# A change to a kernel

A Trainium2 kernel in raw Bass. Each change is traced through the code before it is run; then its result is given, and at the end why.

## The inputs

From the reference program:

~~~python
kernel_name = 'mk_perceiver_d1_seqx_r4_75c85e'
~~~

The reference program's inputs, by name, type and shape:

~~~text
x: float32 [2, 64, 256]
ctx_1024: float32 [2, 1024, 256]
L0_xattn_Wq: float32 [256, 256]
L0_xattn_Wk: float32 [256, 256]
L0_xattn_Wv: float32 [256, 256]
L0_xattn_gru_wih: float32 [768, 256]
L0_xattn_gru_whh: float32 [768, 256]
L0_xattn_gru_bih: float32 [768]
L0_xattn_gru_bhh: float32 [768]
L0_xattn_slot_norm_w: float32 [256]
L0_xattn_input_norm_w: float32 [256]
L0_ffn_Wg: float32 [256, 8]
L0_ffn_bg: float32 [8]
L0_ffn_W1: float32 [8, 256, 1024]
L0_ffn_b1: float32 [8, 1024]
L0_ffn_W2: float32 [8, 1024, 256]
L0_ffn_b2: float32 [8, 256]
L0_ffn_gamma: float32 [256]
L0_ffn_beta: float32 [256]
~~~

## The kernel

This version passes the check below.

~~~python
from contextlib import ExitStack
import concourse.bass as bass
from concourse import mybir
F32 = mybir.dt.float32
U32 = mybir.dt.uint32
ALU = mybir.AluOpType
ACT = mybir.ActivationFunctionType
AX_X = mybir.AxisListType.X
P = 128
PI = 3.1415927410125732
class Steps:
    def __init__(self, sem):
        self.sem, self.base, self.local, self.turn, self.per_turn = sem, 0, 0, None, 0
    def after(self, instruction):
        instruction.then_inc(self.sem, 1)
        self.local += 1
        return self.local
    def count(self, local):
        if self.turn is None:
            return self.base + local
        return self.turn * self.per_turn + (self.base + local)
    def enter(self, turn, per_turn):
        self.base, self.local, self.turn, self.per_turn = self.base + self.local, 0, turn, per_turn
    def leave(self, turns):
        assert self.local == self.per_turn, (self.local, self.per_turn)
        self.base, self.local, self.turn = self.base + turns * self.per_turn, 0, None
def perceiver_layer(nc, x, ctx, attn_w, gru_w, expert_w, cols, rows, b2, out):
    B, M, D = ctx.shape
    T = x.shape[0]
    K = T // B
    C = D // P
    E = expert_w.shape[0]
    MT = M // P
    FC = (expert_w.shape[2] // (2 * C)) // P
    FF = FC * P
    G = 3 * C
    TURNS = 3
    HEADS = 16
    DK = D // HEADS
    RMS_EPS, SUM_EPS, LN_EPS, GATE_EPS = 1e-6, 1e-6, 1e-5, 1e-8
    SCALE = float(D) ** -0.5
    assert T == P and B == 2 and C == 2 and MT == 8
    W_SLOT, W_IN = 0, C
    B_IH = 2 * C
    B_HH = B_IH + G
    B1 = B_HH + G
    WG = B1 + E * FC
    NCOLS = WG + C * E
    R_BG, R_GAMMA, R_BETA = 0, E, D + E
    NROWS = 2 * D + E
    assert cols.shape[1] == NCOLS and rows.shape[1] == NROWS
    with ExitStack() as stack:
        def sb(name, shape, dt=F32):
            return stack.enter_context(nc.sbuf_tensor(name, shape, dt))
        def sem(name):
            return stack.enter_context(nc.semaphore(name))
        bank = [None] * 8
        scores_ps = stack.enter_context(nc.psum_tensor("scores_ps", [P, MT, B, T], F32))
        gates_ps = stack.enter_context(nc.psum_tensor("gates_ps", [P, 4 * C, T], F32))
        for i in range(4):
            bank[i] = scores_ps[:, i * MT // 4:(i + 1) * MT // 4, :, :].rearrange("p t b k -> p (t b k)")
        for i in range(2):
            bank[4 + i] = gates_ps[:, i * 2 * C:(i + 1) * 2 * C, :].rearrange("p g k -> p (g k)")
        for i in (6, 7):
            bank[i] = stack.enter_context(nc.psum_tensor(f"bank{i}", [P, 512], F32))[:, :]
        def inside(area):
            at = [0]
            def place(shape):
                n = 1
                for k in shape[1:]:
                    n *= k
                assert at[0] + n <= area.shape[1]
                view = area[:, at[0]:at[0] + n]
                at[0] += n
                if len(shape) == 3:
                    view = view.rearrange("p (a b) -> p a b", a=shape[1])
                return view
            return place
        w1w2 = sb("w1w2", [P, E, 2 * C * FF])
        ctx_n = sb("ctx_n", [P, B, MT, D + 1])
        ctx_t = sb("ctx_t", [P, C, B * M])
        aw = sb("aw", [P, 3, C, D])
        gw = sb("gw", [P, 2, C, G * P])
        w_qk = sb("w_qk", [P, C, D])
        w_vi = sb("w_vi", [P, C, G * P])
        colv = sb("colv", [P, NCOLS])
        rowv = sb("rowv", [P, NROWS])
        b2s = sb("b2s", [E, D])
        xs = sb("xs", [P, D])
        xn = sb("xn", [P, D])
        ident = sb("ident", [P, P])
        ones = sb("ones", [P, P])
        same_slot = sb("same_slot", [P, P])
        slots = sb("slots", [P, C, T])
        attn = sb("attn", [P, MT, B, K])
        s_copy = sb("s_copy", [P, 2, MT // 4 * P])
        neg_max = sb("neg_max", [P, MT, B])
        den = sb("den", [P, MT, B])
        loop_tile = inside(aw[:, :, :, :].rearrange("p w c d -> p (w c d)"))
        sq = loop_tile([P, C, T])
        q_t = loop_tile([P, C, T])
        rz = loop_tile([P, 2 * C, T])
        hh = loop_tile([P, C, T])
        half_slots = loop_tile([P, C, T])
        rh = sb("rh", [P, C, T])
        nn = sb("nn", [P, C, T])
        u_n = sb("u_n", [P, D])
        u_t = sb("u_t", [P, C, T])
        rms = sb("rms", [P, T])
        rrms = sb("rrms", [P, T])
        c_inv = sb("c_inv", [P, 1])
        b_rz = sb("b_rz", [P, 2 * C])
        b_hn = sb("b_hn", [P, C])
        ms = sb("ms", [P, B, MT])
        rms_ctx = sb("rms_ctx", [P, B, MT])
        r_ctx = sb("r_ctx", [P, B, MT])
        st6 = sb("st6", [P, 6])
        mv = sb("mv", [P, 2])
        dev = sb("dev", [P, 1])
        eps = sb("eps", [P, 3])
        rstd = sb("rstd", [P, 1])
        later = inside(ctx_t[:, :, :].rearrange("p c m -> p (c m)"))
        x1 = later([P, D])
        red = later([P, DK])
        mean_h = later([P, 1])
        m_t = sb("m_t", [DK, P])
        ang = later([P, K])
        mixw = later([P, K])
        row_sum = sb("row_sum", [P, 1])
        row_inv = sb("row_inv", [P, 1])
        x2 = later([P, D])
        xf_t = later([P, C, T])
        gl = later([P, E])
        g8 = later([P, 8])
        gneg = later([P, 1])
        gsum = later([P, 1])
        ginv = later([P, 1])
        gtop = later([P, 8])
        gix = sb("gix", [P, 8], U32)
        gixf = later([P, 8])
        iota = sb("iota", [P, E])
        pick = later([P, 2, E])
        cw = later([P, E])
        cw_t = sb("cw_t", [E, P])
        h_t = later([P, 4, T])
        acc = later([P, D])
        fin = later([P, D])
        x_in, cols_in, rows_in, b2_in = sem("x_in"), sem("cols_in"), sem("rows_in"), sem("b2_in")
        wqk_in, wv_in, wih_in, whh_in = sem("wqk_in"), sem("wv_in"), sem("wih_in"), sem("whh_in")
        ctx_in = [[sem(f"ctx_in{b}_{h}") for h in range(2)] for b in range(B)]
        expert_in = [sem(f"expert_in{e}") for e in range(E)]
        out_done = sem("out_done")
        pool_step, consts_ready = sem("pool_step"), sem("consts_ready")
        vec_step = sem("vec_step")
        ln_ready = sem("ln_ready")
        eps_ready = sem("eps_ready")
        var_ready = sem("var_ready")
        dev_ready = sem("dev_ready")
        x1_ready = sem("x1_ready")
        x1n_ready = sem("x1n_ready")
        ctx_sq = sem("ctx_sq")
        ctx_sq_vec = sem("ctx_sq_vec")
        ctx_rms = sem("ctx_rms")
        r_ready = sem("r_ready")
        ctx_n_act, ctx_n_vec = sem("ctx_n_act"), sem("ctx_n_vec")
        pair_t = sem("pair_t")
        pair_act, pair_vec = sem("pair_act"), sem("pair_vec")
        x_t = sem("x_t")
        w_qk_done, w_vi_done = sem("w_qk_done"), sem("w_vi_done")
        w_qk_out = sem("w_qk_out")
        w_vi_vec, w_vi_act = sem("w_vi_vec"), sem("w_vi_act")
        slots_ready = sem("slots_ready")
        sq_ready = sem("sq_ready")
        ssq_ready = sem("ssq_ready")
        rms_ready = sem("rms_ready")
        q_raw = sem("q_raw")
        gh_ready = sem("gh_ready")
        q_ready = sem("q_ready")
        s_rows_ready = sem("s_rows_ready")
        s_copied = sem("s_copied")
        scores_ready = sem("scores_ready")
        max_ready = sem("max_ready")
        exp_ready = sem("exp_ready")
        attn_ready = sem("attn_ready")
        u_raw = sem("u_raw")
        u_n_ready = sem("u_n_ready")
        u_turned = sem("u_turned")
        u_ready = sem("u_ready")
        r_done, z_done = sem("r_done"), sem("z_done")
        xn_done = sem("xn_done")
        r_gate = sem("r_gate")
        z_gate = sem("z_gate")
        n_pre = sem("n_pre")
        n_ready = sem("n_ready")
        slots_back = sem("slots_back")
        red_ready, m_raw, m_ready, ang_raw = sem("red_ready"), sem("m_raw"), sem("m_ready"), sem("ang_raw")
        ang_ready, sin_ready, sin2_ready, mix_exp = (
            sem("ang_ready"), sem("sin_ready"), sem("sin2_ready"), sem("mix_exp"))
        mixed = sem("mixed")
        xf_ready = sem("xf_ready")
        gate_raw, gate_ready, gate_exp, cw_ready, cw_turned, cw_t_ready, bias2 = (
            sem("gate_raw"), sem("gate_ready"), sem("gate_exp"), sem("cw_ready"), sem("cw_turned"),
            sem("cw_t_ready"), sem("bias2"))
        hidden, gelu_done, down_done, y_ready, y_folded = (
            sem("hidden"), sem("gelu_done"), sem("down_done"), sem("y_ready"), sem("y_folded"))
        fin_ready = sem("fin_ready")
        r_ps = bank[6][:, 0:C * T].rearrange("p (c k) -> p c k", c=C)
        q_ps = bank[6][:, C * T:2 * C * T].rearrange("p (c k) -> p c k", c=C)
        z_ps = gates_ps[:, 0:C, :]
        hn_ps = gates_ps[:, 2 * C:3 * C, :]
        xn_ps = [gates_ps[:, 3 * C, :], q_ps[:, 0, :]]
        u_ps = bank[7][:, 0:D + 1]
        ut_ps = [bank[3 - c][:, 0:T] for c in range(C)]
        ssq_ps = bank[7][:, 512 - T:512]
        xf_ps = [bank[7][:, 0:T], bank[4][:, 0:T]]
        gate_ps = bank[5][:, 0:E]
        GROUPS = 4
        GT = MT // GROUPS
        def group(tile, g):
            return tile[:, g * GT:(g + 1) * GT]
        def s_rows(g):
            return bank[g % 2][:, 0:GT * P]
        def s_turned(g):
            return bank[(2 + g) % 4][:, 0:GT * T].rearrange("p (t b k) -> p t b k", t=GT, b=B)
        pair_banks = [4, 5, 7]
        PAIRS = B * MT // 2
        def context_tile(b, t):
            return ctx_n[:, b, t, 0:D].rearrange("p (c m) -> p c m", c=C)
        def squares_at(b, t):
            o = (b * MT + t) * P
            return ctx_t[:, :, o:o + P]
        def pair_act_count(j):
            return j // 2 + 1
        def pair_vec_count(j):
            return (j + 1) // 2
        def combined(i):
            return ((bank[2 * i], slice(0, 512)), (bank[2 * i + 1][:, 0:G * P - 512], slice(512, G * P)))
        block = stack.enter_context(nc.Block())
        @block.sync
        def _(sp):
            sp.dma_start(xs[:, :], x[:, :]).then_inc(x_in, 16)
            sp.dma_start(colv[:, :], cols[:, :]).then_inc(cols_in, 16)
            sp.dma_start(aw[:, 0:2, :, :], attn_w[:, 0:2, :, :]).then_inc(wqk_in, 16)
            def load_context(b):
                src = ctx[b].rearrange("(p t) d -> p t d", t=MT)
                for h in range(2):
                    part = slice(h * MT // 2, (h + 1) * MT // 2)
                    sp.dma_start(ctx_n[:, b, part, 0:D], src[:, part, :]).then_inc(ctx_in[b][h], 16)
            load_context(0)
            sp.dma_start(aw[:, 2, :, :], attn_w[:, 2, :, :]).then_inc(wv_in, 16)
            sp.dma_start(gw[:, 0, :, :], gru_w[:, 0, :, :]).then_inc(wih_in, 16)
            load_context(1)
            sp.dma_start(gw[:, 1, :, :], gru_w[:, 1, :, :]).then_inc(whh_in, 16)
            sp.dma_start(rowv[:, :], rows.to_broadcast([P, NROWS])).then_inc(rows_in, 16)
            sp.dma_start(b2s[:, :], b2[:, :]).then_inc(b2_in, 16)
            for e in range(E):
                sp.dma_start(w1w2[:, e, :], expert_w[e]).then_inc(expert_in[e], 16)
            sp.wait_ge(fin_ready, 1)
            sp.dma_start(out[:, :], fin[:, :]).then_inc(out_done, 16)
            sp.wait_ge(out_done, 16)
        @block.gpsimd
        def _(pool):
            def diagonal(m, base):
                return pool.affine_select(out=m[:, :], in_=m[:, :], compare_op=ALU.not_equal, fill=1.0,
                                          base=base, pattern=[[-1, P]], channel_multiplier=1)
            pool.memset(eps[:, 0:1], RMS_EPS).then_inc(eps_ready, 1)
            pool.memset(eps[:, 1:2], LN_EPS).then_inc(eps_ready, 1)
            pool.memset(eps[:, 2:3], SUM_EPS / P).then_inc(eps_ready, 1)
            pool.memset(ident[:, :], 0.0).then_inc(pool_step, 1)
            pool.wait_ge(pool_step, 1)
            diagonal(ident, 0).then_inc(consts_ready, 1)
            pool.memset(ones[:, :], 1.0).then_inc(consts_ready, 1)
            pool.memset(ctx_n[:, :, :, D:D + 1], 1.0).then_inc(consts_ready, 1)
            pool.memset(same_slot[:, :], 0.0).then_inc(pool_step, 1)
            pool.wait_ge(pool_step, 2)
            for i, base in enumerate((0, K, -K)):
                diagonal(same_slot, base).then_inc(pool_step, 1)
                pool.wait_ge(pool_step, 3 + i)
            pool.iota(iota[:, :], pattern=[[1, E]], base=0, channel_multiplier=0,
                      allow_small_or_imprecise_dtypes=True).then_inc(consts_ready, 1)
        CONSTS = 4
        @block.scalar
        def _(act):
            def context_squares(b):
                for t in range(1, MT, 2):
                    act.wait_ge(ctx_in[b][t * 2 // MT], 16)
                    last = act.activation(squares_at(b, t), context_tile(b, t), ACT.Square,
                                          accum_out=ms[:, b, t:t + 1])
                last.then_inc(ctx_sq, 1)
            def context_scale(b):
                act.wait_ge(ctx_sq, b + 1)
                act.wait_ge(ctx_sq_vec, b + 1)
                act.activation(rms_ctx[:, b, :], ms[:, b, :], ACT.Sqrt, scale=1.0 / D, bias=eps[:, 0:1])\
                   .then_inc(ctx_rms, 1)
                act.wait_ge(r_ready, b + 1)
                for t in range(1, MT, 2):
                    act.activation(ctx_n[:, b, t, 0:D], ctx_n[:, b, t, 0:D], ACT.Copy,
                                   scale=r_ctx[:, b, t:t + 1]).then_inc(ctx_n_act, 1)
            def copy_pairs(b):
                for j in range(b * MT // 2, (b + 1) * MT // 2, 2):
                    act.wait_ge(pair_t, j + 1)
                    src = bank[pair_banks[j % 3]].rearrange("p (c m) -> p c m", c=C)
                    act.activation(ctx_t[:, :, j * 2 * P:(j + 1) * 2 * P], src, ACT.Copy).then_inc(pair_act, 1)
            def deviation(n):
                act.wait_ge(var_ready, n)
                act.activation(dev[:, :], mv[:, 1:2], ACT.Sqrt, bias=eps[:, 1:2]).then_inc(dev_ready, 1)
            act.wait_ge(eps_ready, 3)
            deviation(1)
            context_squares(0)
            context_scale(0)
            copy_pairs(0)
            context_squares(1)
            context_scale(1)
            act.wait_ge(w_vi_done, 1)
            act.wait_ge(cols_in, 16)
            for src, cols_of in combined(0):
                last = act.activation(w_vi[:, 0, cols_of], src, ACT.Copy, scale=colv[:, W_IN:W_IN + 1])
            last.then_inc(w_vi_act, 1)
            copy_pairs(1)
            def slots_rms(turn):
                act.wait_ge(ssq_ready, turn + 1)
                act.activation(rms[:, :], ssq_ps, ACT.Sqrt, scale=1.0 / D, bias=eps[:, 0:1]).then_inc(rms_ready, 1)
            def softmax_and_gates(turn):
                for g in range(GROUPS):
                    act.wait_ge(max_ready, turn * GROUPS + (g + 1))
                    for t in range(g * GT, (g + 1) * GT):
                        for b in range(B):
                            last = act.activation(attn[:, t, b, :], s_turned(g)[:, t - g * GT, b, :], ACT.Exp,
                                                  bias=neg_max[:, t, b:b + 1], accum_out=den[:, t, b:b + 1])
                        last.then_inc(exp_ready, 1)
                act.wait_ge(r_done, turn + 1)
                for c in range(C):
                    last = act.activation(rz[:, c, :], r_ps[:, c, :], ACT.Tanh, scale=0.5, bias=b_rz[:, c:c + 1])
                last.then_inc(r_gate, 1)
                act.wait_ge(z_done, turn + 1)
                for c in range(C):
                    act.activation(rz[:, C + c, :], z_ps[:, c, :], ACT.Tanh, scale=0.5,
                                   bias=b_rz[:, C + c:C + c + 1]).then_inc(z_gate, 1)
                for c in range(C):
                    act.wait_ge(n_pre, turn * C + (c + 1))
                    act.activation(nn[:, c, :], nn[:, c, :], ACT.Tanh,
                                   bias=colv[:, B_IH + 2 * C + c:B_IH + 2 * C + c + 1]).then_inc(n_ready, 1)
            slots_rms(0)
            with act.Fori(0, TURNS - 1) as turn:
                softmax_and_gates(turn)
                slots_rms(turn + 1)
            softmax_and_gates(TURNS - 1)
            deviation(2)
            act.wait_ge(ang_ready, 1)
            act.activation(ang[:, :], ang[:, :], ACT.Sin, scale=0.5).then_inc(sin_ready, 1)
            act.wait_ge(sin2_ready, 1)
            act.activation(mixw[:, :], mixw[:, :], ACT.Exp, accum_out=row_sum[:, 0:1]).then_inc(mix_exp, 1)
            deviation(3)
            act.wait_ge(gate_ready, 1)
            act.activation(gl[:, :], gate_ps, ACT.Exp, bias=gneg[:, 0:1], accum_out=gsum[:, 0:1])\
               .then_inc(gate_exp, 1)
            for n in range(E * FC):
                act.wait_ge(hidden, n + 1)
                if n >= 4:
                    act.wait_ge(down_done, n - 3)
                act.activation(h_t[:, n % 4, :], bank[n % 4][:, 0:T], ACT.Gelu,
                               bias=colv[:, B1 + n:B1 + n + 1]).then_inc(gelu_done, 1)
            deviation(4)
        @block.tensor
        def _(pe):
            pe.wait_ge(eps_ready, 3)
            pe.wait_ge(consts_ready, 3)
            pe.wait_ge(wqk_in, 16)
            for i in range(C):
                for c in range(C):
                    last = pe.matmul(bank[3][:, i * D:(i + 1) * D], aw[:, 0, c, i * P:(i + 1) * P],
                                     aw[:, 1, c, :], start=(c == 0), stop=(c == C - 1))
            last.then_inc(w_qk_done, 1)
            pe.wait_ge(ln_ready, 1)
            for c in range(C):
                last = pe.transpose(q_ps[:, c, :], xn[:, c * P:(c + 1) * P], ident[:, :])
            last.then_inc(x_t, 1)
            def turn_pair(j):
                b, t = divmod(2 * j, MT)
                pe.wait_ge(ctx_n_vec, b * MT // 2 + t // 2 + 1)
                pe.wait_ge(ctx_n_act, b * MT // 2 + t // 2 + 1)
                if j >= 3:
                    if (j - 3) % 2:
                        pe.wait_ge(pair_vec, pair_vec_count(j - 3))
                    else:
                        pe.wait_ge(pair_act, pair_act_count(j - 3))
                for c in range(C):
                    for k in range(2):
                        o = (2 * c + k) * P
                        last = pe.transpose(bank[pair_banks[j % 3]][:, o:o + P],
                                            ctx_n[:, b, t + k, c * P:(c + 1) * P], ident[:, :])
                last.then_inc(pair_t, 1)
            def combine(i):
                for dst, cols_of in combined(i):
                    for c in range(C):
                        last = pe.matmul(dst, aw[:, 2, c, i * P:(i + 1) * P], gw[:, 0, c, cols_of],
                                         start=(c == 0), stop=(c == C - 1))
                last.then_inc(w_vi_done, 1)
            for j in range(PAIRS // 2):
                turn_pair(j)
            pe.wait_ge(wv_in, 16)
            pe.wait_ge(wih_in, 16)
            combine(0)
            pe.wait_ge(w_qk_out, 1)
            combine(1)
            for j in range(PAIRS // 2, PAIRS):
                turn_pair(j)
            pe.wait_ge(whh_in, 16)
            with pe.Fori(0, TURNS) as turn:
                def hidden_gate(gate, dst, c):
                    for i in range(C):
                        g = gate * C + i
                        last = pe.matmul(dst[:, i, :], gw[:, 1, c, g * P:(g + 1) * P], slots[:, c, :],
                                         start=(i == 0 and c == 0), stop=False, skip_group_check=True)
                    return last
                pe.wait_ge(w_qk_out, 1)
                def r_and_query(c):
                    pe.wait_ge(slots_ready, turn * C + (c + 1))
                    hidden_gate(0, r_ps, c)
                    for i in range(C):
                        last = pe.matmul(q_ps[:, i, :], w_qk[:, c, i * P:(i + 1) * P], slots[:, c, :],
                                         start=False, stop=(c == C - 1), skip_group_check=True)
                    return last
                r_and_query(0)
                pe.wait_ge(pair_act, PAIRS // 2)
                pe.wait_ge(pair_vec, PAIRS // 2)
                pe.wait_ge(sq_ready, turn + 1)
                for c in range(C):
                    last = pe.matmul(ssq_ps, ones[:, :], sq[:, c, :], start=(c == 0), stop=(c == C - 1))
                last.then_inc(ssq_ready, 1)
                r_and_query(1).then_inc(q_raw, 1)
                for c in range(C):
                    last = hidden_gate(2, hn_ps, c)
                last.then_inc(gh_ready, 1)
                for c in range(C):
                    hidden_gate(1, z_ps, c)
                pe.wait_ge(w_vi_act, 1)
                pe.wait_ge(w_vi_vec, 1)
                def score(g):
                    if g >= 2:
                        pe.wait_ge(s_copied, turn * GROUPS + (g - 1))
                    for c in range(C):
                        if g == 0:
                            pe.wait_ge(q_ready, turn * C + (c + 1))
                        for b in range(B):
                            o = (b * MT + g * GT) * P
                            last = pe.matmul(s_rows(g)[b * K:(b + 1) * K, :], q_t[:, c, b * K:(b + 1) * K],
                                             ctx_t[:, c, o:o + GT * P], start=(c == 0), stop=(c == C - 1),
                                             skip_group_check=True)
                    last.then_inc(s_rows_ready, 1)
                def turn_scores(g):
                    pe.wait_ge(s_copied, turn * GROUPS + (g + 1))
                    for t in range(GT):
                        last = pe.transpose(bank[(2 + g) % 4][:, t * T:(t + 1) * T],
                                            s_copy[:, g % 2, t * P:(t + 1) * P], ident[:, :])
                    last.then_inc(scores_ready, 1)
                def update(g):
                    for t in range(g * GT, (g + 1) * GT):
                        pe.wait_ge(attn_ready, turn * MT + (t + 1))
                        for b in range(B):
                            last = pe.matmul(u_ps[b * K:(b + 1) * K, :], attn[:, t, b, :], ctx_n[:, b, t, :],
                                             start=(t == 0), stop=(t == MT - 1), skip_group_check=True)
                        if t == 0:
                            pe.matmul(u_ps[:, D:D + 1], ones[:, :], eps[:, 2:3], start=False, stop=False,
                                      skip_group_check=True)
                    return last
                score(0)
                score(1)
                turn_scores(0)
                score(2)
                turn_scores(1)
                score(3)
                turn_scores(2)
                update(0)
                turn_scores(3)
                update(1)
                update(2)
                update(3).then_inc(u_raw, 1)
                for c in range(C):
                    pe.wait_ge(u_n_ready, turn * C + (c + 1))
                    pe.transpose(ut_ps[c], u_n[:, c * P:(c + 1) * P], ident[:, :]).then_inc(u_turned, 1)
                def input_gate(i, dst, c, **flags):
                    return pe.matmul(dst, w_vi[:, c, i * P:(i + 1) * P], u_t[:, c, :],
                                     stop=(c == C - 1), skip_group_check=True, **flags)
                for c in range(C):
                    pe.wait_ge(u_ready, turn * C + (c + 1))
                    for i in range(C):
                        last = input_gate(i, r_ps[:, i, :], c, start=False)
                last.then_inc(r_done, 1)
                for i in range(C):
                    for c in range(C):
                        last = input_gate(C + i, z_ps[:, i, :], c, start=False)
                last.then_inc(z_done, 1)
                for i in range(C):
                    if i == 1:
                        pe.wait_ge(r_gate, turn + 1)
                    for c in range(C):
                        last = input_gate(2 * C + i, xn_ps[i], c, start=(i == 1 and c == 0))
                    last.then_inc(xn_done, 1)
            for c in range(C):
                pe.matmul(bank[0][:, c * P:(c + 1) * P], ident[:, :], xs[:, c * P:(c + 1) * P],
                          start=(c == 0), stop=False, skip_group_check=True)
            for c in range(C):
                pe.wait_ge(slots_ready, TURNS * C + (c + 1))
                last = pe.matmul(bank[0][:, c * P:(c + 1) * P], slots[:, c, :], ident[:, :], start=False,
                                 stop=True, skip_group_check=True)
            last.then_inc(slots_back, 1)
            pe.wait_ge(consts_ready, CONSTS)
            pe.wait_ge(red_ready, 1)
            pe.matmul(bank[7][0:DK, 0:P], red[:, :], same_slot[:, :], start=True, stop=True).then_inc(m_raw, 1)
            pe.wait_ge(m_ready, 1)
            pe.matmul(bank[7][:, P:P + K], m_t[:, :], m_t[:, 0:K], start=True, stop=True).then_inc(ang_raw, 1)
            pe.wait_ge(x1n_ready, 1)
            pe.wait_ge(mix_exp, 1)
            for b in range(B):
                own = slice(b * K, (b + 1) * K)
                last = pe.matmul(bank[6][own, 0:D], mixw[own, :], xn[own, :], start=True, stop=True)
            last.then_inc(mixed, 1)
            pe.wait_ge(rows_in, 16)
            pe.matmul(gate_ps, ident[:, :], rowv[:, R_BG:R_BG + E], start=True, stop=False,
                      skip_group_check=True)
            for c in range(C):
                pe.wait_ge(ln_ready, c + 2)
                pe.transpose(xf_ps[c], xn[:, c * P:(c + 1) * P], ident[:, :]).then_inc(x_t, 1)
            for c in range(C):
                pe.wait_ge(xf_ready, c + 1)
                last = pe.matmul(gate_ps, xf_t[:, c, :], colv[:, WG + c * E:WG + (c + 1) * E],
                                 start=False, stop=(c == C - 1), skip_group_check=True)
            last.then_inc(gate_raw, 1)
            def up(n):
                e, f = divmod(n, FC)
                if f == 0:
                    pe.wait_ge(expert_in[e], 16)
                if n >= 4:
                    pe.wait_ge(gelu_done, n - 3)
                for c in range(C):
                    last = pe.matmul(bank[n % 4][:, 0:T], w1w2[:, e, c * FF + f * P:c * FF + (f + 1) * P],
                                     xf_t[:, c, :], start=(c == 0), stop=(c == C - 1))
                last.then_inc(hidden, 1)
            def down(n):
                e, f = divmod(n, FC)
                pe.wait_ge(gelu_done, n + 1)
                if f == 0 and e >= 2:
                    pe.wait_ge(y_folded, e - 1)
                o = C * FF + f * D
                last = pe.matmul(bank[4 + e % 2][:, 0:D], h_t[:, n % 4, :], w1w2[:, e, o:o + D],
                                 start=(f == 0), stop=(f == FC - 1))
                last.then_inc(down_done, 1)
            LAG = 3
            for n in range(E * FC + LAG):
                if n < E * FC:
                    up(n)
                if n >= LAG:
                    down(n - LAG)
                if n == 6:
                    pe.wait_ge(cw_ready, 1)
                    pe.transpose(bank[7][0:E, 256:256 + P], cw[:, :], ident[:, :]).then_inc(cw_turned, 1)
                if n == 8:
                    pe.wait_ge(cw_t_ready, 1)
                    pe.wait_ge(b2_in, 16)
                    pe.matmul(bank[6][:, 256:256 + D], cw_t[:, :], b2s[:, :], start=True, stop=True)\
                      .then_inc(bias2, 1)
        @block.vector
        def _(dve):
            steps = Steps(vec_step)
            def step(instruction):
                dve.wait_ge(vec_step, steps.count(steps.after(instruction)))
            def layernorm_stats(src):
                step(dve.bn_stats(st6[:, :], src))
                dve.bn_aggr(mv[:, :], st6[:, :]).then_inc(var_ready, 1)
            def layernorm_scale(n):
                dve.wait_ge(dev_ready, n)
                step(dve.reciprocal(rstd[:, :], dev[:, :]))
            def layernorm(dst, src):
                return dve.tensor_scalar(dst, src, mv[:, 0:1], rstd[:, 0:1], ALU.subtract, ALU.mult)
            dve.wait_ge(x_in, 16)
            layernorm_stats(xs[:, :])
            layernorm_scale(1)
            layernorm(xn[:, :], xs[:, :]).then_inc(ln_ready, 1)
            dve.wait_ge(cols_in, 16)
            step(dve.tensor_tensor(b_rz[:, :], colv[:, B_IH:B_IH + 2 * C], colv[:, B_HH:B_HH + 2 * C], ALU.add))
            dve.tensor_scalar(b_rz[:, :], b_rz[:, :], 0.5, None, ALU.mult)
            dve.tensor_scalar(b_hn[:, :], colv[:, B_HH + 2 * C:B_HH + G], 0.5, None, ALU.mult)
            def context_squares(b):
                for t in range(0, MT, 2):
                    dve.wait_ge(ctx_in[b][t * 2 // MT], 16)
                    last = dve.tensor_tensor_reduce(squares_at(b, t), context_tile(b, t), context_tile(b, t), 1.0, 0.0,
                                                    ALU.mult, ALU.add, ms[:, b, t:t + 1])
                last.then_inc(ctx_sq_vec, 1)
            def context_scale(b):
                dve.wait_ge(ctx_rms, b + 1)
                dve.reciprocal(r_ctx[:, b, :], rms_ctx[:, b, :]).then_inc(r_ready, 1)
                dve.wait_ge(r_ready, b + 1)
                for t in range(0, MT, 2):
                    dve.tensor_scalar(ctx_n[:, b, t, 0:D], ctx_n[:, b, t, 0:D], r_ctx[:, b, t:t + 1], None,
                                      ALU.mult).then_inc(ctx_n_vec, 1)
            def copy_pairs(b):
                for j in range(b * MT // 2 + 1, (b + 1) * MT // 2, 2):
                    dve.wait_ge(pair_t, j + 1)
                    src = bank[pair_banks[j % 3]].rearrange("p (c m) -> p c m", c=C)
                    dve.tensor_copy(ctx_t[:, :, j * 2 * P:(j + 1) * 2 * P], src).then_inc(pair_vec, 1)
            context_squares(0)
            context_scale(0)
            dve.wait_ge(x_t, 1)
            dve.tensor_copy(slots[:, :, :], q_ps).then_inc(slots_ready, C)
            copy_pairs(0)
            dve.wait_ge(w_qk_done, 1)
            for i in range(C):
                last = dve.tensor_scalar(w_qk[:, i, :], bank[3][:, i * D:(i + 1) * D],
                                         colv[:, W_SLOT + i:W_SLOT + i + 1], SCALE, ALU.mult, ALU.mult)
            last.then_inc(w_qk_out, 1)
            context_squares(1)
            context_scale(1)
            def square_slots():
                dve.tensor_tensor(sq[:, :, :], slots[:, :, :], slots[:, :, :], ALU.mult).then_inc(sq_ready, 1)
            dve.wait_ge(w_vi_done, C)
            dve.wait_ge(slots_ready, C)
            square_slots()
            copy_pairs(1)
            for src, cols_of in combined(1):
                last = dve.tensor_scalar(w_vi[:, 1, cols_of], src, colv[:, W_IN + 1:W_IN + 2], None, ALU.mult)
            last.then_inc(w_vi_vec, 1)
            def per_chunk(col):
                return col.unsqueeze(2).to_broadcast([P, C, T])
            with dve.Fori(0, TURNS) as turn:
                steps.enter(turn, STEPS_PER_TURN)
                dve.wait_ge(slots_ready, (turn + 1) * C)
                half = steps.after(dve.tensor_scalar(half_slots[:, :, :], slots[:, :, :], 0.5, None, ALU.mult))
                dve.wait_ge(rms_ready, turn + 1)
                step(dve.reciprocal(rrms[:, :], rms[:, :]))
                dve.wait_ge(q_raw, turn + 1)
                for c in range(C):
                    dve.scalar_tensor_tensor(out=q_t[:, c, :], in0=q_ps[:, c, :], scalar=colv[:, W_IN + c:W_IN + c + 1],
                                             in1=rrms[:, :], op0=ALU.mult, op1=ALU.mult).then_inc(q_ready, 1)
                dve.wait_ge(gh_ready, turn + 1)
                step(dve.scalar_tensor_tensor(out=hh[:, :, :], in0=hn_ps, scalar=0.5,
                                              in1=per_chunk(b_hn[:, :]), op0=ALU.mult, op1=ALU.add))
                def maximum(g):
                    dve.wait_ge(scores_ready, turn * GROUPS + (g + 1))
                    dve.tensor_reduce(group(neg_max, g), s_turned(g), AX_X, ALU.max, negate=True)\
                       .then_inc(max_ready, 1)
                def normalise(g):
                    for t in range(g * GT, (g + 1) * GT):
                        dve.wait_ge(exp_ready, turn * MT + (t + 1))
                        step(dve.reciprocal(den[:, t, :], den[:, t, :]))
                        dve.tensor_tensor(attn[:, t, :, :], attn[:, t, :, :],
                                          den[:, t, :].unsqueeze(2).to_broadcast([P, B, K]), ALU.mult)\
                           .then_inc(attn_ready, 1)
                def copy_scores(g):
                    dve.wait_ge(s_rows_ready, turn * GROUPS + (g + 1))
                    if g >= 2:
                        dve.wait_ge(scores_ready, turn * GROUPS + (g - 1))
                    dve.tensor_copy(s_copy[:, g % 2, :], s_rows(g)).then_inc(s_copied, 1)
                copy_scores(0)
                copy_scores(1)
                maximum(0)
                copy_scores(2)
                maximum(1)
                normalise(0)
                maximum(2)
                copy_scores(3)
                normalise(1)
                maximum(3)
                normalise(2)
                normalise(3)
                dve.wait_ge(u_raw, turn + 1)
                step(dve.reciprocal(c_inv[:, :], u_ps[:, D:D + 1]))
                for c in range(C):
                    dve.tensor_scalar(u_n[:, c * P:(c + 1) * P], u_ps[:, c * P:(c + 1) * P], c_inv[:, 0:1], None,
                                      ALU.mult).then_inc(u_n_ready, 1)
                for c in range(C):
                    dve.wait_ge(u_turned, turn * C + (c + 1))
                    dve.tensor_copy(u_t[:, c, :], ut_ps[c]).then_inc(u_ready, 1)
                dve.wait_ge(r_gate, turn + 1)
                step(dve.scalar_tensor_tensor(out=rh[:, :, :], in0=rz[:, 0:C, :], scalar=1.0, in1=hh[:, :, :],
                                              op0=ALU.add, op1=ALU.mult))
                dve.wait_ge(vec_step, steps.count(half))
                kept = []
                for c in range(C):
                    dve.wait_ge(xn_done, turn * C + (c + 1))
                    dve.tensor_tensor(nn[:, c, :], xn_ps[c], rh[:, c, :], ALU.add).then_inc(n_pre, 1)
                    dve.wait_ge(z_gate, turn * C + (c + 1))
                    kept.append(steps.after(dve.scalar_tensor_tensor(
                        out=half_slots[:, c, :], in0=rz[:, C + c, :], scalar=1.0, in1=half_slots[:, c, :],
                        op0=ALU.add, op1=ALU.mult)))
                parts = []
                for c in range(C):
                    dve.wait_ge(n_ready, turn * C + (c + 1))
                    parts.append(steps.after(dve.scalar_tensor_tensor(
                        out=hh[:, c, :], in0=rz[:, C + c, :], scalar=1.0, in1=nn[:, c, :],
                        op0=ALU.subtract, op1=ALU.mult)))
                for c in range(C):
                    dve.wait_ge(vec_step, steps.count(max(kept[c], parts[c])))
                    dve.scalar_tensor_tensor(out=slots[:, c, :], in0=hh[:, c, :], scalar=-0.5,
                                             in1=half_slots[:, c, :], op0=ALU.mult, op1=ALU.add)\
                       .then_inc(slots_ready, 1)
                dve.wait_ge(slots_ready, (turn + 2) * C)
                square_slots()
            steps.leave(TURNS)
            dve.wait_ge(slots_back, 1)
            x1_ps = bank[0][:, 0:D]
            layernorm_stats(x1_ps)
            dve.wait_ge(var_ready, 2)
            step(dve.tensor_scalar(mean_h[:, :], mv[:, 0:1], float(HEADS), None, ALU.mult))
            step(dve.tensor_reduce(red[:, :], x1_ps.rearrange("p (h k) -> p k h", h=HEADS), AX_X, ALU.add))
            layernorm_scale(2)
            dve.tensor_scalar(red[:, :], red[:, :], mean_h[:, 0:1], rstd[:, 0:1], ALU.subtract, ALU.mult)\
               .then_inc(red_ready, 1)
            layernorm(xn[:, :], x1_ps).then_inc(x1n_ready, 1)
            dve.wait_ge(m_raw, 1)
            dve.tensor_scalar(m_t[:, :], bank[7][0:DK, 0:P], 1.0 / (B * HEADS), None, ALU.mult).then_inc(m_ready, 1)
            dve.wait_ge(ang_raw, 1)
            dve.tensor_scalar(ang[:, :], bank[7][:, P:P + K], PI, -PI, ALU.min, ALU.max).then_inc(ang_ready, 1)
            dve.tensor_copy(x1[:, :], x1_ps).then_inc(x1_ready, 1)
            dve.wait_ge(sin_ready, 1)
            dve.tensor_tensor(mixw[:, :], ang[:, :], ang[:, :], ALU.mult).then_inc(sin2_ready, 1)
            dve.wait_ge(mix_exp, 1)
            step(dve.reciprocal(row_inv[:, :], row_sum[:, :]))
            dve.wait_ge(x1_ready, 1)
            dve.wait_ge(mixed, 1)
            step(dve.scalar_tensor_tensor(out=x2[:, :], in0=bank[6][:, 0:D], scalar=row_inv[:, 0:1],
                                          in1=x1[:, :], op0=ALU.mult, op1=ALU.add))
            layernorm_stats(x2[:, :])
            layernorm_scale(3)
            for c in range(C):
                chunk = slice(c * P, (c + 1) * P)
                layernorm(xn[:, chunk], x2[:, chunk]).then_inc(ln_ready, 1)
            for c in range(C):
                dve.wait_ge(x_t, c + 2)
                dve.tensor_copy(xf_t[:, c, :], xf_ps[c]).then_inc(xf_ready, 1)
            dve.wait_ge(gate_raw, 1)
            dve.tensor_reduce(gneg[:, :], gate_ps, AX_X, ALU.max, negate=True).then_inc(gate_ready, 1)
            dve.wait_ge(gate_exp, 1)
            step(dve.reciprocal(ginv[:, :], gsum[:, :]))
            step(dve.tensor_scalar(gl[:, :], gl[:, :], ginv[:, 0:1], None, ALU.mult))
            step(dve.max(g8[:, :], gl[:, :]))
            step(dve.max_index(gix[:, :], g8[:, :], gl[:, :]))
            step(dve.tensor_copy(gixf[:, :], gix[:, :]))
            step(dve.tensor_scalar(gtop[:, 0:1], g8[:, 0:1], g8[:, 1:2], GATE_EPS, ALU.add, ALU.add))
            step(dve.reciprocal(gtop[:, 1:2], gtop[:, 0:1]))
            step(dve.tensor_scalar(gtop[:, 2:4], g8[:, 0:2], gtop[:, 1:2], None, ALU.mult))
            for i in range(2):
                step(dve.tensor_scalar(pick[:, i, :], iota[:, :], gixf[:, i:i + 1], gtop[:, 2 + i:3 + i],
                                       ALU.is_equal, ALU.mult))
            dve.tensor_tensor(cw[:, :], pick[:, 0, :], pick[:, 1, :], ALU.add).then_inc(cw_ready, 1)
            dve.wait_ge(cw_turned, 1)
            dve.tensor_copy(cw_t[:, :], bank[7][0:E, 256:256 + P]).then_inc(cw_t_ready, 1)
            dve.wait_ge(rows_in, 16)
            dve.wait_ge(bias2, 1)
            dve.tensor_tensor(x2[:, :], x2[:, :], rowv[:, R_BETA:R_BETA + D], ALU.add)
            step(dve.tensor_copy(acc[:, :], bank[6][:, 256:256 + D]))
            dve.wait_ge(cw_ready, 1)
            for e in range(E):
                dve.wait_ge(down_done, FC * (e + 1))
                dve.scalar_tensor_tensor(out=acc[:, :], in0=bank[4 + e % 2][:, 0:D], scalar=cw[:, e:e + 1],
                                         in1=acc[:, :], op0=ALU.mult, op1=ALU.add).then_inc(y_folded, 1)
                dve.wait_ge(y_folded, e + 1)
            layernorm_stats(acc[:, :])
            dve.wait_ge(var_ready, 4)
            dve.scalar_tensor_tensor(out=acc[:, :], in0=acc[:, :], scalar=mv[:, 0:1], in1=rowv[:, R_GAMMA:R_GAMMA + D],
                                     op0=ALU.subtract, op1=ALU.mult)
            layernorm_scale(4)
            dve.scalar_tensor_tensor(out=fin[:, :], in0=acc[:, :], scalar=rstd[:, 0:1], in1=x2[:, :],
                                     op0=ALU.mult, op1=ALU.add).then_inc(fin_ready, 1)
STEPS_PER_TURN = 17
def kernel(**inputs):
    import numpy as np
    import concourse.bacc as bacc
    from concourse.bass_utils import run_bass_kernel_spmd
    a = {k: np.asarray(v) for k, v in inputs.items()}
    B, K, D = a["x"].shape
    C = D // P
    E = a["L0_ffn_Wg"].shape[1]
    FF = a["L0_ffn_W1"].shape[2]
    def chunked(w):
        return w.reshape(-1, P, w.shape[-1]).transpose(1, 0, 2)
    def column(v):
        return v.reshape(-1, P).T
    x = a["x"].reshape(B * K, D)
    attn_w = np.stack([chunked(a[f"L0_xattn_W{n}"]) for n in "qkv"], axis=1)
    gru_w = np.stack([chunked(a[f"L0_xattn_gru_w{n}h"].T) for n in "ih"], axis=1)
    w1 = a["L0_ffn_W1"].reshape(E, C, P, FF).transpose(0, 2, 1, 3).reshape(E, P, C * FF)
    w2 = a["L0_ffn_W2"].reshape(E, FF // P, P, D).transpose(0, 2, 1, 3).reshape(E, P, C * FF)
    expert_w = np.concatenate([w1, w2], axis=2)
    cols = np.concatenate(
        [column(a["L0_xattn_slot_norm_w"]), column(a["L0_xattn_input_norm_w"]), column(a["L0_xattn_gru_bih"]),
         column(a["L0_xattn_gru_bhh"]), column(a["L0_ffn_b1"].reshape(-1)),
         chunked(a["L0_ffn_Wg"]).reshape(P, C * E)], axis=1)
    rows = np.concatenate([a["L0_ffn_bg"], a["L0_ffn_gamma"], a["L0_ffn_beta"]])[None]
    arrays = {"in_x": x, "in_ctx": a["ctx_1024"], "in_attn_w": attn_w, "in_gru_w": gru_w,
              "in_expert_w": expert_w, "in_cols": cols, "in_rows": rows, "in_b2": a["L0_ffn_b2"]}
    arrays = {k: np.ascontiguousarray(v) for k, v in arrays.items()}
    nc = bacc.Bacc("TRN2", target_bir_lowering=False, num_devices=1)
    args = [nc.dram_tensor(n, v.shape, mybir.dt.from_np(v.dtype), kind="ExternalInput").ap()
            for n, v in arrays.items()]
    out = nc.dram_tensor("out", x.shape, F32, kind="ExternalOutput").ap()
    perceiver_layer(nc, *args, out)
    r = run_bass_kernel_spmd(nc, [arrays], core_ids=[0])
    return r.results[0]["out"].reshape(B, K, D)
~~~

## The check

Each version is built for the chip and then run in the instruction-level simulator with its race detector on. The run must end, and the outputs must be finite and agree with the reference within bounds. A version can fail by a data race, a semaphore race, a deadlock, NaN or inf, wrong values, a read of memory that it has not written, or a refusal by the build. The simulator fills memory that was never written with NaN and refuses most reads of bytes that still belong to an earlier tile.

## Change 1, to the kernel above

~~~diff
--- before.py
+++ after.py
@@ -106,8 +106,8 @@
         nn = sb("nn", [P, C, T])
         u_n = sb("u_n", [P, D])
         u_t = sb("u_t", [P, C, T])
-        rms = sb("rms", [P, T])
-        rrms = sb("rrms", [P, T])
+        rms = sb("rms", [P, 1])
+        rrms = sb("rrms", [P, 1])
         c_inv = sb("c_inv", [P, 1])
         b_rz = sb("b_rz", [P, 2 * C])
         b_hn = sb("b_hn", [P, C])
@@ -211,7 +211,7 @@
         xn_ps = [gates_ps[:, 3 * C, :], q_ps[:, 0, :]]
         u_ps = bank[7][:, 0:D + 1]
         ut_ps = [bank[3 - c][:, 0:T] for c in range(C)]
-        ssq_ps = bank[7][:, 512 - T:512]
+        ssq_ps = bank[7][:, 511:512]
         xf_ps = [bank[7][:, 0:T], bank[4][:, 0:T]]
         gate_ps = bank[5][:, 0:E]
         GROUPS = 4
@@ -365,16 +365,16 @@
         def _(pe):
             pe.wait_ge(eps_ready, 3)
             pe.wait_ge(consts_ready, 3)
-            pe.wait_ge(wqk_in, 16)
-            for i in range(C):
-                for c in range(C):
-                    last = pe.matmul(bank[3][:, i * D:(i + 1) * D], aw[:, 0, c, i * P:(i + 1) * P],
-                                     aw[:, 1, c, :], start=(c == 0), stop=(c == C - 1))
-            last.then_inc(w_qk_done, 1)
             pe.wait_ge(ln_ready, 1)
             for c in range(C):
                 last = pe.transpose(q_ps[:, c, :], xn[:, c * P:(c + 1) * P], ident[:, :])
             last.then_inc(x_t, 1)
+            pe.wait_ge(wqk_in, 16)
+            for i in range(C):
+                for c in range(C):
+                    last = pe.matmul(bank[3][:, i * D:(i + 1) * D], aw[:, 0, c, i * P:(i + 1) * P],
+                                     aw[:, 1, c, :], start=(c == 0), stop=(c == C - 1))
+            last.then_inc(w_qk_done, 1)
             def turn_pair(j):
                 b, t = divmod(2 * j, MT)
                 pe.wait_ge(ctx_n_vec, b * MT // 2 + t // 2 + 1)
@@ -414,26 +414,20 @@
                                          start=(i == 0 and c == 0), stop=False, skip_group_check=True)
                     return last
                 pe.wait_ge(w_qk_out, 1)
-                def r_and_query(c):
+                for c in range(C):
                     pe.wait_ge(slots_ready, turn * C + (c + 1))
-                    hidden_gate(0, r_ps, c)
                     for i in range(C):
                         last = pe.matmul(q_ps[:, i, :], w_qk[:, c, i * P:(i + 1) * P], slots[:, c, :],
-                                         start=False, stop=(c == C - 1), skip_group_check=True)
-                    return last
-                r_and_query(0)
+                                         start=(c == 0 and i == 0), stop=(c == C - 1), skip_group_check=True)
+                last.then_inc(q_raw, 1)
                 pe.wait_ge(pair_act, PAIRS // 2)
                 pe.wait_ge(pair_vec, PAIRS // 2)
+                for c in range(C):
+                    hidden_gate(1, z_ps, c)
                 pe.wait_ge(sq_ready, turn + 1)
                 for c in range(C):
-                    last = pe.matmul(ssq_ps, ones[:, :], sq[:, c, :], start=(c == 0), stop=(c == C - 1))
+                    last = pe.matmul(ssq_ps, sq[:, c, :], ones[:, 0:1], start=(c == 0), stop=(c == C - 1))
                 last.then_inc(ssq_ready, 1)
-                r_and_query(1).then_inc(q_raw, 1)
-                for c in range(C):
-                    last = hidden_gate(2, hn_ps, c)
-                last.then_inc(gh_ready, 1)
-                for c in range(C):
-                    hidden_gate(1, z_ps, c)
                 pe.wait_ge(w_vi_act, 1)
                 pe.wait_ge(w_vi_vec, 1)
                 def score(g):
@@ -477,8 +471,13 @@
                 update(2)
                 update(3).then_inc(u_raw, 1)
                 for c in range(C):
+                    last = hidden_gate(2, hn_ps, c)
+                last.then_inc(gh_ready, 1)
+                for c in range(C):
                     pe.wait_ge(u_n_ready, turn * C + (c + 1))
                     pe.transpose(ut_ps[c], u_n[:, c * P:(c + 1) * P], ident[:, :]).then_inc(u_turned, 1)
+                for c in range(C):
+                    hidden_gate(0, r_ps, c)
                 def input_gate(i, dst, c, **flags):
                     return pe.matmul(dst, w_vi[:, c, i * P:(i + 1) * P], u_t[:, c, :],
                                      stop=(c == C - 1), skip_group_check=True, **flags)
@@ -581,6 +580,8 @@
             step(dve.tensor_tensor(b_rz[:, :], colv[:, B_IH:B_IH + 2 * C], colv[:, B_HH:B_HH + 2 * C], ALU.add))
             dve.tensor_scalar(b_rz[:, :], b_rz[:, :], 0.5, None, ALU.mult)
             dve.tensor_scalar(b_hn[:, :], colv[:, B_HH + 2 * C:B_HH + G], 0.5, None, ALU.mult)
+            dve.wait_ge(x_t, 1)
+            dve.tensor_copy(slots[:, :, :], q_ps).then_inc(slots_ready, C)
             def context_squares(b):
                 for t in range(0, MT, 2):
                     dve.wait_ge(ctx_in[b][t * 2 // MT], 16)
@@ -601,8 +602,6 @@
                     dve.tensor_copy(ctx_t[:, :, j * 2 * P:(j + 1) * 2 * P], src).then_inc(pair_vec, 1)
             context_squares(0)
             context_scale(0)
-            dve.wait_ge(x_t, 1)
-            dve.tensor_copy(slots[:, :, :], q_ps).then_inc(slots_ready, C)
             copy_pairs(0)
             dve.wait_ge(w_qk_done, 1)
             for i in range(C):
@@ -626,15 +625,12 @@
                 steps.enter(turn, STEPS_PER_TURN)
                 dve.wait_ge(slots_ready, (turn + 1) * C)
                 half = steps.after(dve.tensor_scalar(half_slots[:, :, :], slots[:, :, :], 0.5, None, ALU.mult))
+                dve.wait_ge(q_raw, turn + 1)
+                for c in range(C):
+                    dve.tensor_scalar(q_t[:, c, :], q_ps[:, c, :], colv[:, W_IN + c:W_IN + c + 1], None,
+                                      ALU.mult).then_inc(q_ready, 1)
                 dve.wait_ge(rms_ready, turn + 1)
                 step(dve.reciprocal(rrms[:, :], rms[:, :]))
-                dve.wait_ge(q_raw, turn + 1)
-                for c in range(C):
-                    dve.scalar_tensor_tensor(out=q_t[:, c, :], in0=q_ps[:, c, :], scalar=colv[:, W_IN + c:W_IN + c + 1],
-                                             in1=rrms[:, :], op0=ALU.mult, op1=ALU.mult).then_inc(q_ready, 1)
-                dve.wait_ge(gh_ready, turn + 1)
-                step(dve.scalar_tensor_tensor(out=hh[:, :, :], in0=hn_ps, scalar=0.5,
-                                              in1=per_chunk(b_hn[:, :]), op0=ALU.mult, op1=ALU.add))
                 def maximum(g):
                     dve.wait_ge(scores_ready, turn * GROUPS + (g + 1))
                     dve.tensor_reduce(group(neg_max, g), s_turned(g), AX_X, ALU.max, negate=True)\
@@ -650,7 +646,8 @@
                     dve.wait_ge(s_rows_ready, turn * GROUPS + (g + 1))
                     if g >= 2:
                         dve.wait_ge(scores_ready, turn * GROUPS + (g - 1))
-                    dve.tensor_copy(s_copy[:, g % 2, :], s_rows(g)).then_inc(s_copied, 1)
+                    dve.tensor_scalar(s_copy[:, g % 2, :], s_rows(g), rrms[:, 0:1], None, ALU.mult)\
+                       .then_inc(s_copied, 1)
                 copy_scores(0)
                 copy_scores(1)
                 maximum(0)
@@ -671,6 +668,9 @@
                 for c in range(C):
                     dve.wait_ge(u_turned, turn * C + (c + 1))
                     dve.tensor_copy(u_t[:, c, :], ut_ps[c]).then_inc(u_ready, 1)
+                dve.wait_ge(gh_ready, turn + 1)
+                step(dve.scalar_tensor_tensor(out=hh[:, :, :], in0=hn_ps, scalar=0.5,
+                                              in1=per_chunk(b_hn[:, :]), op0=ALU.mult, op1=ALU.add))
                 dve.wait_ge(r_gate, turn + 1)
                 step(dve.scalar_tensor_tensor(out=rh[:, :, :], in0=rz[:, 0:C, :], scalar=1.0, in1=hh[:, :, :],
                                               op0=ALU.add, op1=ALU.mult))
~~~

### Trace

1. Hunks in order.
   - `rms`, `rrms` shrink from `[P, T]` to `[P, 1]`.
   - `ssq_ps` becomes the single column 511 of bank 7.
   - PE prologue: the `x` transposes (bank 6, `x_t`) now precede the `w_qk` product (bank 3, `w_qk_done`).
   - PE loop: the query product comes alone and first with its own `start` (bank 6, `q_raw`); z hidden gates (bank 4) precede the sum of squares, whose operands are swapped.
   - PE loop: hn hidden gates (bank 5, `gh_ready`) move after `update(3)`; r hidden gates (bank 6) move after the `u_n` transposes.
   - DVE: the `slots` copy moves ahead of `context_squares(0)`.
   - DVE: `q_t` is scaled by the column only, and `rrms` is computed after it.
   - DVE: `copy_scores` multiplies by `rrms[:, 0:1]`.
   - DVE: `hh` is computed after the `u_t` copies.

2. Does the swapped sum of squares give the right layout? `pe.matmul(ssq_ps, sq[:, c, :], ones[:, 0:1], ...)` is `lhsT.T @ rhs`, so token k lands on partition k with the sum over P, and c = 0, 1 accumulate to D = 256 terms. The output is `[128, 1]`, matching `rms`. `s_rows(g)[b * K:(b + 1) * K, :]` puts token b·64+k on the same partition, so `rrms[:, 0:1]` scales the right row. Scores are linear in q, so moving the factor is exact up to rounding. A one-column fp32 product already occurs with `eps[:, 2:3]`, written to `u_ps[:, D:D + 1]`, so the shape is a familiar one.

3. Who writes `rrms` before its first read? `step(dve.reciprocal(rrms...))` waits its own `vec_step` count before `copy_scores(0)`. `rms` comes from ACT behind `rms_ready` at turn+1. ACT's next write of `rms` needs `ssq_ready`, which needs `sq_ready`, issued by DVE at the end of the turn after that reciprocal was waited for. Ordered on turns 0, 1 and 2.

4. Step count: half 1, rrms 1, eight normalisations, c_inv 1, hh 1, rh 1, kept 2, parts 2. That is 17, equal to `STEPS_PER_TURN`. The assertion holds.

5. Prologue: could the earlier wait on `x_t` deadlock? PE needs `eps_ready` 3, `consts_ready` 3 and `ln_ready` 1. DVE issues `layernorm(xn...)` before its new wait, and `deviation(1)` is the first ACT job. PE then waits `wqk_in`, a DMA nothing holds. `turn_pair(0)` needs scaled contexts, which DVE and ACT produce after the `slots` copy. No cycle. `slots_ready` becomes 2 once, as formerly.

6. Bank 6 flags. The q product at c=0, i=0 has `start` true and clears the bank; i=1 finds clear bits and overwrites; c=1 adds. The Trainium skill's PSUM page states this zero-region behaviour. On turn 0 the transposes in `q_ps` were read by the copy behind `slots_ready`, which PE awaits. Later `hidden_gate(0, r_ps, c)` clears bank 6 again; q was read by DVE before `q_ready` reached turn·2+2, awaited in `score(0)`. Then `input_gate(..., start=False)` adds to r. `xn_ps[1]` starts after `r_gate`, when r has been consumed. On the next turn q waits `slots_ready`, which follows the DVE reads of `xn_ps[1]`.

7. Banks 4 and 7. z hidden gates come after `pair_act`, `pair_vec` = 8, and after the second `slots_ready` of the turn, itself behind the last `z_gate` waits. Nothing else touches bank 4 until the input gates. The sum of squares in bank 7 is read by ACT before `rms_ready`; `u_ps` writing needs `attn_ready`, which is downstream through DVE. Both are ordered.

8. Slots lifetime: r and hn hidden gates now read `slots` late. DVE rewrites `slots[:, c, :]` after `xn_done`, which PE signals later in its in-order stream. Each `n_pre` waits on that `xn_done`, and the new slots wait on the resulting `n_ready`. Safe.

9. Bank 5 holds both `hn_ps` (gates 4:6) and `xn_ps[0]` (gate 6). The hidden gate with `start` clears the bank's bits; `xn_ps[0]` uses `start=False`, so it overwrites at c=0 and adds at c=1. Values are right. The question is who accesses the bank at once.

10. DVE order now: `u_ready` for c=0, `u_ready` for c=1, wait `gh_ready`, then read `hn_ps` into `hh`. PE order: wait `u_ready` turn·2+2, last r matmuls, four z matmuls, then `input_gate(2 * C + i, xn_ps[i], c, ...)` at i=0, which writes bank 5. The `r_gate` wait applies only `if i == 1`.

11. Does any line order the `hn_ps` read before that write? The last DVE signal PE waits for is the second `u_ready`, issued before the read. `r_gate` comes from ACT and guards only i=1. `gh_ready` goes the other way. Formerly the read was issued and step-waited before `copy_scores(0)`, so every `u_ready` followed it; the moved block takes that ordering away. On turn 0 the wait is for 2, on turn 1 for 4, on turn 2 for 6: each is met before the read begins.

12. Do the accesses count as a conflict although their columns differ? The PSUM page says a PE write and a VectorE read in one bank and the same quadrants collide even at disjoint columns, and that guarding must be by bank. Both cover all 128 partitions of bank 5. In time, six matmuls usually give DVE a head start, but no semaphore enforces it. The passing lines keep concurrent PE and reader banks apart, for instance the `r_gate` wait for `xn_ps[1]` beside `r_ps`, and `ut_ps` on banks 3 and 2.

13. Other neighbours: `hh` written late overlays `aw[:, 2]`, last read by `combine(1)`, long before. `parts` overwrites `hh` after the `rh` step. `q_t` is rewritten behind `q_raw`, after the prior turn's scores in PE order.

14. Weighing: values, step count, shapes and waits against deadlock all hold. The one fault is the unordered bank 5 pair, PE writing `xn_ps[0]` against DVE reading `hn_ps`, present from turn 0. The forecast is a data race reported as a bank conflict; a pass remains possible if only accesses that overlap in simulated time are flagged.

Verdict before the run: it fails with a data race (chance of passing: 22 in 100).

### Result

The version failed with a data race.

~~~text
PsumBankConflict: PSUM bank conflict (core 0): PE WRITE(gates_ps) and the earlier DVE READ(gates_ps) both use PSUM bank 5, partitions 0-31, and nothing orders them: the earlier instruction is DVE instruction #77 and engine PE is only synchronized with DVE instructions through #76.
Prior Instruction I-1220 : DVE TensorScalarPtr wait:S[gh_ready]>=R[DVE_tmp_1092] out=[dt.float32@aw_set+1024:[[1536, 128], [1, 256]]] in=[dt.float32@gates_ps_set+512:[[1024, 128], [1, 256]], 0.5, dt.float32@b_hn_set:[[2, 128], [1, 2], [0, 128]]] op0=AluOpType.mult reverse0=False op1=AluOpType.add reverse1=False apply_transpose=False is_tensor_scalar_addr=False is_scalar_tensor_tensor=True is_tensor_tensor_scan=False negate_second_output=False  update:S[vec_step]++1
Current Instruction I-657 :  PE Matmult out=[dt.float32@gates_ps_set+768:[[1024, 128], [1, 128]]] in=[dt.float32@u_t_set:[[256, 128], [1, 128]], dt.float32@w_vi_set+512:[[1536, 128], [1, 128]]] start_tensor_calc=False stop_tensor_calc=False tile_size=(128, 128) tile_position=(0, 0) 
~~~

## Trying a fix

Steps 10 and 11 found this fault. The DVE read is I-1220, instruction #77, of `hn_ps` in bank 5; the PE write is I-657 into `xn_ps[0]`, and PE is synchronized only through #76, the second `u_ready` copy. A repair can put the read before `u_ready`, a signal PE already awaits.

~~~diff
--- before.py
+++ after.py
@@ -666,10 +666,10 @@
                     dve.tensor_scalar(u_n[:, c * P:(c + 1) * P], u_ps[:, c * P:(c + 1) * P], c_inv[:, 0:1], None,
                                       ALU.mult).then_inc(u_n_ready, 1)
-                for c in range(C):
-                    dve.wait_ge(u_turned, turn * C + (c + 1))
-                    dve.tensor_copy(u_t[:, c, :], ut_ps[c]).then_inc(u_ready, 1)
                 dve.wait_ge(gh_ready, turn + 1)
                 step(dve.scalar_tensor_tensor(out=hh[:, :, :], in0=hn_ps, scalar=0.5,
                                               in1=per_chunk(b_hn[:, :]), op0=ALU.mult, op1=ALU.add))
+                for c in range(C):
+                    dve.wait_ge(u_turned, turn * C + (c + 1))
+                    dve.tensor_copy(u_t[:, c, :], ut_ps[c]).then_inc(u_ready, 1)
                 dve.wait_ge(r_gate, turn + 1)
                 step(dve.scalar_tensor_tensor(out=rh[:, :, :], in0=rz[:, 0:C, :], scalar=1.0, in1=hh[:, :, :],
~~~

The step wait completes the `hn_ps` read before either `u_ready` is raised, and PE awaits both before `input_gate` writes bank 5. No cycle arises: PE signals `gh_ready` before it waits for `u_n_ready`. The steps per turn remain 17. PE meanwhile writes only banks 3, 2 and 6. The main risk is another bank pair hidden by this first failure; the other moved products appear ordered, so a pass is likely. Chance of passing: 91 in 100.

The patched version passed the check.

The pass confirms that finishing the `hh` read before either `u_ready` closes the pair; it says nothing of the head start in step 12, and the patched version was not run on a chip. The patch cures the fault. Moving the read before `u_ready` is one repair, not the only one: PE could instead wait, before `input_gate` writes bank 5, for a new signal raised by the `hh` step. The printed patch gives up the chance for the `hh` step to run beside PE's r and z input gates. The late hn gates and all other hunks stay. The printed code shows no second place to mend.

## Why change 1 failed

A PSUM read and the next write of its bank and quadrant by another engine need a signal, or a chain of signals through other engines, that starts after the read and is awaited before the write. In the passing kernel the read was step-waited before `copy_scores(0)`, so every later DVE signal of the turn followed it. The Trainium skill's PSUM page makes the bank and quadrant the unit and says that colliding reads mostly return wrong data. By that page the results on a chip would be at risk whenever the two overlap in time; no run here shows how often they do.

The trace in hindsight. Steps 9 to 12 decided it.

Step 7 is false in "`pair_act`, `pair_vec` = 8" if it is read per semaphore: PAIRS is 2·8/2 = 8, so each wait is on `PAIRS // 2`, which is 4. Its ordering conclusion is unaffected.

Step 12's head start is a guess about timing. The result settles step 14's doubt: the checker objected on ordering, saying "nothing orders them". The step count of 17 in step 4 recounts correctly, and it stays 17 in the patched version, which only moves the `hh` step.

To carry over. When a PSUM read is moved later on its engine, find the next write of the same bank and quadrant by another engine. Check that the writer waits, directly or through another engine, for a signal that the reading engine raises after the read; different columns of the bank do not excuse the pair.
